# A change to a kernel

A Trainium2 kernel in raw Bass. Each change is traced through the code before it is run; then its result is given, and at the end why.

## The inputs

The reference program's inputs, by name, type and shape:

~~~text
x: float32 [8, 512, 32, 32]
L0_conv_Wq: float32 [512, 512]
L0_conv_bq: float32 [512]
L0_conv_Wk: float32 [512, 512]
L0_conv_bk: float32 [512]
L0_conv_Wv: float32 [512, 512]
L0_conv_bv: float32 [512]
L1_conv_weight: float32 [512, 512, 3, 3]
L1_conv_bias: float32 [512]
L1_conv_mask_weight: float32 [512]
L1_conv_filter: float32 [512, 1]
~~~

## The kernel

This version passes the check below. Parts that the changes do not touch are left out, as marked.

~~~python
# ... lines 1 to 4 stand in the diff
F16 = mybir.dt.float16
I32 = mybir.dt.int32
ALU = mybir.AluOpType
ACT = mybir.ActivationFunctionType
AX = mybir.AxisListType
P = 128
B, C, HW = 8, 512, 32
S = HW * HW
NC = C // P
HALF = 512
TOK = 128
D = 64
SEG = C // D
HPI = S // TOK
HPH = HALF // TOK
GRP = 16
WSCALE = 256.0
# ... lines 22 to 27 stand in the diff
UC = 192
UNIT_SLOTS = (1, 2, 4, 5)
UQ = B * len(UNIT_SLOTS)
PAIRS = B // 2
K8 = 2 * NC
PW = HW + 2
TJ = HW // 4
BLK = PW * (TJ + 1)
RK = 4 * BLK
NPOS = 6
U_AT = (0, 2, 3, 4, 5, 1)
VN = K8 * PW * TJ
B_Q, B_K, B_CONV, B_MASKW, B_FILT = 0, 4, 8, 12, 16
class Count:
    def __init__(self, per):
        self.n, self.per, self.i, self.entry = 0, per, None, 0
    def loop(self, i):
        self.i, self.entry = i, self.n
    def done(self, passes):
        assert self.n - self.entry == self.per, (self.n - self.entry, self.per)
        self.i, self.n = None, self.entry + self.per * passes
    def value(self):
        return self.n if self.i is None else self.i * self.per + self.n
def bank_turn(n, period, banks=3):
    left = (0, 4, 2)[period % banks]
    def bank_of(k):
        k %= period
        return k % banks if k < period - left else (k - period) % 2
    return bank_of(n), next(d for d in range(1, period) if bank_of(n - d) == bank_of(n))
def ring_items(u, nxt, prev, v_units, stat):
    first = sum(MAX_QUOTA[:u])
    tiles = [("max", first + k) for k in range(MAX_QUOTA[u])] if nxt else []
# ... lines 60 to 65 left out
    if prev and u == 2:
# ... lines 67 to 72 left out
def build(nc, x, wqT, wkT, wvT, chan, bv, wcu, const, out):
# ... lines 74 to 83 left out
    with top:
        def sem(name):
            return top.enter_context(nc.semaphore(name))
# ... lines 87 to 99 left out
        mwf = sb(top, "mwf", [P, NC], F32)
        ident = cst[:, C_ID:C_ID + P]
        grp = cst[:, C_GRP:C_GRP + P]
        ones = cst[:, C_ONE:C_ONE + D]
# ... lines 104 to 111 left out
        s1 = {n: sem(n) for n in (
            "w_loaded0", "w_loaded1", "w_hi_done", "w_split", "x_loaded", "x_first0", "x_first1", "x_first2",
            "x_first3", "xr_loaded0", "xr_loaded1", "kb_clear", "xn_ready", "xn_hi", "xn_split",
# ... lines 115 to 118 left out
        def statistics(dve, signal, step, cols):
# ... lines 120 to 124 left out
            def moments(k, half, src):
                chain(dve.bn_stats(bn[:, k, half], src))
# ... lines 127 to 131 left out
            def centre(src, release):
                chain(dve.tensor_copy(gmv[:, 0:cols].rearrange("p c k -> p (c k)"), src[:, 0:2 * cols]))
# ... lines 134 to 137 left out
                chain(dve.tensor_tensor(dm[:, 0:cols], dm[:, 0:cols], dm[:, 0:cols], ALU.mult))
            def finish(src, release):
                v, t0, t1, rs = ve[:, 0:cols], nt[:, 0, 0:cols], nt[:, 1, 0:cols], rstd[:, 0:cols]
                chain(dve.scalar_tensor_tensor(out=v, in0=src[:, 0:cols], scalar=EPS, in1=gmv[:, 0:cols, 1],
# ... lines 142 to 146 left out
                chain(dve.tensor_scalar(rs.bitcast(I32), t0.bitcast(I32), -1.0, MAGIC, ALU.mult, ALU.add))
                for _ in range(4):
                    sync()
                    chain(dve.tensor_tensor(t0, rs, rs, ALU.mult))
                    sync()
                    chain(dve.scalar_tensor_tensor(out=t1, in0=t0, scalar=-0.5, in1=v,
                                                   op0=ALU.mult, op1=ALU.mult))
                    sync()
                    chain(dve.scalar_tensor_tensor(out=rs, in0=t1, scalar=1.5, in1=rs,
                                                   op0=ALU.add, op1=ALU.mult))
                sync()
                chain(dve.scalar_tensor_tensor(out=nbias[:, 0:cols], in0=gmv[:, 0:cols, 0], scalar=-1.0, in1=rs,
                                               op0=ALU.mult, op1=ALU.mult))
# ... lines 160 to 162 left out
        _, STAT_AGG, STAT_DEV, STAT_STEPS = stat_steps(NC)
# ... lines 164 to 171 left out
        w_hi = sb(st1, "w_hi", [P, 3, NC, C], F16)
# ... lines 173 to 180 left out
        val, xr, k_a, q_a, k_b, q_b = ([] for _ in range(6))
        for half in range(2):
# ... lines 183 to 186 left out
            own = [(val, "val", [P, HPH, C], F32), (xr, "xr", [P, NC, HALF], F32)] + [
                (v, name, [P, SEG, HALF], F16) for v, name in ((k_a, "k_a"), (q_a, "q_a"), (k_b, "k_b"), (q_b, "q_b"))]
# ... lines 189 to 199 left out
        q_av, q_bv = ([v[half][:].rearrange("p (j e) t -> p e j t", e=2) for half in range(2)] for v in (q_a, q_b))
        stage = prob[:].rearrange("p (a k) n -> p a k n", a=2)
        PER_RING = HPI * (16 + 1 + 1) + 2 * HPH + 2
        def tokens(s):
            return s // HPH, slice((s % HPH) * TOK, (s % HPH + 1) * TOK)
# ... lines 205 to 215 left out
        v_ring2.append(sb(st2, "v_2", [P, 2, VN], F16))
        u_slab.append(sb(st2, "u_slab3", [P, 2, NC, C], F16))
        v_ring2.append(sb(st2, "v_3", [P, 2, VN], F16))
        m_sum = sb(st2, "m_sum", [P, 512], F32)
        m_dif = sb(st2, "m_dif", [P, 512], F32)
        y = sb(st2, "y", [P, NC, 4, 512], F32)
        res = [sb(st2, f"res{n}", [P, 2, S], F32) for n in range(2)]
        NV, NU = len(v_ring2), len(u_slab)
        r_k = r_mem[:, 0:K8 * RK].rearrange("p (q k h w) -> p k q h w", k=K8, q=4, h=PW)
        r_flat = r_mem[:, 0:K8 * RK].rearrange("p (q k n) -> p k q n", k=K8, q=4)
        r_row, r_left = (r_mem[:, lo:lo + K8 * RK].rearrange("p (r w) -> p r w", w=TJ + 1) for lo in (0, TJ))
        QR = K8 * PW
        d_of = [r_left[:, 3 * QR - 1:4 * QR - 1, 0:TJ]] + [r_row[:, q * QR:(q + 1) * QR, 0:TJ] for q in range(4)] \
            + [r_row[:, 0:QR, 1:TJ + 1]]
        rows, cols, wrow, wcol = (tab_mem[:, k] for k in range(4))
        rows, wrow = rows[:, :, 0:PW], wrow[:, :, 0:PW]
        mask_v = [v[:, 0:RK].rearrange("p (q n) -> p q n", q=4) for v in (t_a, t_b)]
        def v_view(v):
            return v.rearrange("p (k h w) -> p k h w", k=K8, h=PW)
        def v_rows(v):
            return v.rearrange("p (r w) -> p r w", w=TJ)
        s2 = {n: sem(n) for n in (
            "u_loaded0", "u_loaded1", "u_loaded2", "u_loaded3", "u_used", "tile_in0", "tile_in1", "stat2_step",
            "sum2_full", "sum2_free", "pad_clear", "mask_step", "tables", "r_normed", "mask_out", "mask_used",
            "relu_done", "v_step", "v_made", "v_cast", "v_split", "conv_full", "free0", "free1", "y_step",
            "final_done", "res_in0", "res_in1", "y_stored0", "y_stored1", "tile_stored0", "tile_stored1")}
        def bank_at(pos, co):
            return bank[4 * (pos % 2) + co]
        def free_sem(pos):
# ... lines 245 to 250 stand in the diff
            for c in range(NC):
                sp.dma_start(xr[0][:, c], x_img[0][:, c, 0:HALF]).then_inc(s1[f"x_first{c}"], 16)
                sp.dma_start(xs[:, c], x_img[0][:, c, HALF:S]).then_inc(s1[f"x_first{c}"], 16)
            sp.dma_start(cst[:], const).then_inc(s_const, 16)
            sp.dma_start(prm[:], chan).then_inc(s_const, 16)
            sp.dma_start(bv_row[:], bv.partition_broadcast(P)).then_inc(s_const, 16)
            for n, (k, w) in enumerate(((1, wkT), (0, wqT), (2, wvT))):
                if n == 2:
                    sp.wait_ge(s1["w_split"], 1)
                sp.dma_start(stage[:, n % 2], w.rearrange("(c p) n -> p c n", p=P)).then_inc(s1[f"w_loaded{n % 2}"], 16)
            for c in range(NC):
                sp.wait_ge(s1[f"x_first{c}"], 32)
            sp.sem_inc(s1["xr_loaded0"], 16)
            def move_qk(which, t, half, first=False):
                sp.wait_ge(s1["qk_split"], 2 + 8 * t + 4 * (which + 1))
                if not first:
                    sp.sem_inc(s_passed, 1)
                    sp.wait_ge(s1["exp_done"], 4 + 64 * (t - 1))
                hi_to = ((k_a, 0), (k_b, 0)) if which == 0 else ((q_a, 0), (q_a, D))
                lo_to = (k_a, D) if which == 0 else (q_b, 0)
                for e in range(2):
                    src = slice(e * D, (e + 1) * D)
                    for dst, p0 in hi_to:
                        sp.dma_start(dst[half][p0:p0 + D, e::2, :], qk_hi[src, which]).then_inc(s1["qk_moved"], 16)
                    dst, p0 = lo_to
                    sp.dma_start(dst[half][p0:p0 + D, e::2, :], qk_lo[src, which]).then_inc(s1["qk_moved"], 16)
            def send_shift(h, s):
                half, tok = tokens(s)
                sp.wait_ge(s1["shift_sent"], h + 1)
                sp.dma_start(q_b[half][D:D + 1, :, tok], shift[:, s % 2]).then_inc(s1["shift_row"], 16)
            def send_sums(h):
                sp.wait_ge(s1["den_out"], h + 1)
                for e in range(2):
                    sp.dma_start(den_col[e * D:(e + 1) * D], den_sb[e * D:e * D + 1].rearrange("a (p n) -> a p n", n=8))\
# ... lines 285 to 288 left out
                for e in range(2):
                    sp.dma_start(den_sb[e * D:(e + 1) * D], recip_row[e].partition_broadcast(D))\
# ... lines 291 to 328 left out
            def slot(img, s, prev=True, nxt=True, more=True, ahead=True):
                t = img * 2 + s // HPH
                r = s % HPH
# ... lines 332 to 355 left out
                if r == 1 and (s < HPH or more):
                    move_qk(0, t + 1, 1 - s // HPH)
                if r == 2 and (s < HPH or more):
                    move_qk(1, t + 1, 1 - s // HPH)
                if r == 1 and (s < HPH or more):
                    sp.wait_ge(s1["x1_stored"], 16 + 16 * t)
                    if s < HPH:
                        src = x_img[img][:, :, HALF:S]
                    else:
                        src = x_img[img + 1][:, :, 0:HALF]
                    sp.dma_start(xr[1 - s // HPH][:], src).then_inc(s1[f"xr_loaded{1 - s // HPH}"], 16)
                if prev:
# ... lines 368 to 381 left out
                if r == 0 and prev:
# ... lines 383 to 389 left out
            sp.wait_ge(s1["kb_clear"], 6)
            move_qk(0, 0, 0, first=True)
            move_qk(1, 0, 0, first=True)
# ... lines 393 to 395 left out
            slot(0, 0, prev=False)
# ... lines 397 to 456 left out
                                load_tile(pair + 1, 1 + ky)
                            if at == (1, 1):
                                load_tile(pair + 1, 4)
                                load_tile(pair + 1, 5)
                            if at == (2, 2):
                                load_tile(pair + 1, 6)
                                load_tile(pair + 1, 7)
            for co in range(NC):
                store_out(PAIRS - 1, co)
            for b in range(2):
                sp.wait_ge(s2[f"y_stored{b}"], 16 * (2 * PAIRS - 1))
                sp.wait_ge(s2[f"tile_stored{b}"], 16)
        @block.tensor
        def _(pe):
            ring = Count(PER_RING)
            def take():
                b, ago = bank_turn(ring.n, PER_RING)
                if ring.n >= ago:
                    pe.wait_ge(s1["ring_free"], ring.value() + 3 - ago)
                dst = v_ring[b]
                ring.n += 1
                return dst
            def stat_item(img, k):
                dst = take()
                pe.wait_ge(s_stat, img * STAT_STEPS + (STAT_AGG, STAT_DEV)[k])
                statistics_sum(pe, dst, k, NC).then_inc(s1["ring_full"], 1)
            def first_pair_stat(k):
                dst = take()
                pe.wait_ge(s2["stat2_step"], (S2_AGG, S2_DEV)[k])
# ... lines 486 to 492 stand in the diff
                    if which + j > 0:
                        pe.wait_ge(s1["qk_out"], 4 * which + j)
                else:
                    pe.wait_ge(s1["qk_out"], 8 * t + 4 * which + j + 1)
# ... lines 497 to 502 stand in the diff
            def project_value(t, half, g):
                pe.wait_ge(s1["xn_split"], 2 + 4 * (t + 1))
                dst = take()
                steps = [(a, b, c) for c in range(NC) for a, b in
                         ((xn_hi, w_hi), (xn_hi, w_lo), (xn_lo, w_hi))]
                for n, (a, b, c) in enumerate(steps):
                    mm = pe.matmul(dst[:], a[:, half, c, g * TOK:(g + 1) * TOK], b[:, 2, c],
                                   start=(n == 0), stop=(n == len(steps) - 1))
                mm.then_inc(s1["ring_full"], 1)
            def max_tile(s, m):
                half, tok = tokens(s)
                dst = take()
                pe.matmul(dst[:].rearrange("p (k t) -> p k t", t=TOK), q_a[half][:, m // 2, tok],
                          k_a[half][:, 4 * (m % 2):4 * (m % 2) + 4, tok],
                          start=True, stop=True).then_inc(s1["ring_full"], 1)
            def shift_item(h):
                dst = take()
                pe.wait_ge(s1["min_done"], h + 1)
                pe.matmul(dst[0:SEG, 0:TOK], nmin[:], ident, start=True, stop=True).then_inc(s1["ring_full"], 1)
            def den_item(h, par):
                dst = take()
                pe.wait_ge(s1["sum0"], 7 + 7 * (h + 1))
                pe.matmul(dst[0:D, :], ones, psum_acc[:, par, 0], start=True, stop=True)
                pe.wait_ge(s1["sum1"], 7 + 7 * (h + 1))
                pe.matmul(dst[D:P, :], ones, psum_acc[:, par, 1], start=True, stop=True).then_inc(s1["ring_full"], 1)
            def scores(h, s, u, part):
                half, tok = tokens(s)
                k_op, q_op = ((k_a, q_av), (k_b, q_bv))[part]
                for e in range(2):
# ... lines 532 to 538 left out
            def weigh(h, s, kc):
# ... lines 540 to 542 left out
                for e in range(2):
                    pe.wait_ge(s1["exp_done"], 4 + 16 * h + 2 * kc + e + 1)
                    pe.matmul(pv_bank[e * D:(e + 1) * D, :], val[s // HPH][:, s % HPH, kc * D:(kc + 1) * D],
# ... lines 546 to 548 left out
                weigh(h, s, 2 * n)
                weigh(h, s, 2 * n + 1)
            def slot(img, s, prev=True, nxt=True, more=True):
                h = img * HPI + s
                t = img * 2 + s // HPH
                r = s % HPH
                proj = r < 3 and (s < HPH or more)
                for u in range(UNITS):
                    items = ring_items(u, nxt, prev, proj and r == 2, stat_units(s, more))
                    def run(place):
                        for kind, a in items[place]:
                            if kind == "max":
                                max_tile((s + 1) % HPI, a)
                            elif kind == "value":
                                project_value(t + 1, 1 - s // HPH, a)
                            elif kind == "stat":
                                if more:
                                    stat_item(img + 1, a)
                                else:
                                    first_pair_stat(a)
                            elif kind == "shift":
                                shift_item(h + 1)
                            else:
                                den_item(h - 1, (s - 1) % 2)
                    if u == 0 and nxt and r == 3:
                        pe.wait_ge(s1["qk_moved"], 192 * (t + 2))
                    run("a")
                    scores(h, s, u, 0)
                    run("b")
                    if u == 0:
# ... lines 579 to 585 stand in the diff
                        weigh_pair(h - 1, (s - 1) % HPI, SEG // 2 - 1)
                    if u >= 2 and u % 2 == 0:
                        weigh_pair(h, s, u // 2 - 1)
            pe.sem_inc(s1["pv_done"], 8)
            pe.wait_ge(s_const, 48)
            stat_item(0, 0)
            stat_item(0, 1)
            for which in range(2):
                pe.wait_ge(s1["w_split"], which + 1)
                for j in range(NC):
                    project_qk(0, 0, which, j, first=True)
            pe.wait_ge(s1["w_split"], 3)
            for g in range(HPH):
                project_value(0, 0, g)
# ... lines 600 to 605 stand in the diff
                ring.loop(i)
                for s in range(1, HPI):
                    slot(i, s)
                slot(i + 1, 0)
            ring.done(B - 2)
            for s in range(1, HPI):
                slot(B - 2, s)
            slot(B - 1, 0)
            for s in range(1, HPI):
                slot(B - 1, s, nxt=s < HPI - 1, more=False)
            weigh_pair(B * HPI - 1, HPI - 1, SEG // 2 - 1)
            den_item(B * HPI - 1, 1)
            def group_sum(pair, k):
                pe.wait_ge(s2["stat2_step"], S2_STEPS * pair + (S2_AGG, S2_DEV)[k])
                pe.wait_ge(free_sem(k), freed(pair - 1, k, NC - 1))
                statistics_sum(pe, bank_at(k, NC - 1), k, K8).then_inc(s2["sum2_full"], 1)
            def filter_rows(pair, pos, ky, co):
                g = NPOS * pair + pos
                slab = u_slab[(3 * g + ky) % NU]
                image = v_view(v_ring2[g % NV][:, 0]), v_view(v_ring2[g % NV][:, 1])
                for n, (c, l, v) in enumerate((c, l, v) for c in range(NC) for l, v in ((0, 0), (0, 1), (1, 0))):
                    mm = pe.matmul(bank_at(pos, co)[:].rearrange("p (i n) -> p i n", i=2),
                                   slab[:, l, c, co * P:(co + 1) * P],
                                   image[v][:, 2 * c:2 * c + 2, ky:ky + HW].rearrange("p i h w -> p i (h w)"),
                                   start=(ky == 0 and n == 0), stop=(ky == 2 and n == 3 * NC - 1))
                return mm
            def bank_wait(pair, pos, co):
                g = NPOS * pair + pos
                if g >= 2:
# ... lines 635 to 666 left out
        def _(act):
            def normed(img, half, c, first=False):
# ... lines 669 to 671 left out
                if first:
                    dst = psum_acc[:, c // 2, c % 2]
                    if half == 1:
                        act.wait_ge(s1["xn_split"], k - 1)
                    src = xs[:, c] if half else xr[0][:, c]
                else:
                    act.wait_ge(s1["x_loaded"], 64 * img - 16 * (1 - half))
                    act.wait_ge(s1["xn_split"], img * 8 + k + 2)
                    src = xs[:, c]
                act.activation(dst[:], src, ACT.Identity,
                               bias=nbias[:, c:c + 1], scale=rstd[:, c:c + 1]).then_inc(s1["xn_ready"], 1)
                act.activation(xn_hi[:, half, c], src, ACT.Identity,
                               bias=nbias[:, c:c + 1], scale=rstd[:, c:c + 1]).then_inc(s1["xn_hi"], 1)
            def qk_evacuate(t, which, j, first=False):
                act.wait_ge(s1["qk_ready"], 8 * t + 4 * which + j + 1)
                act.wait_ge(s1["qk_split"], 8 * t + 4 * which + j + 1)
                col = (B_K, B_Q)[which] + j
                src = pv_bank if first and j % 2 else qk_bank
                act.activation(qk32[:, j % 2], src[:], ACT.Identity, bias=prm[:, col:col + 1],
                               scale=1.0 / WSCALE).then_inc(s1["qk_full"], 1)
                if j == 0 and not first:
                    act.wait_ge(s1["qk_moved"], 192 * t)
                act.activation(qk_hi[:, which, j], src[:], ACT.Identity, bias=prm[:, col:col + 1],
                               scale=1.0 / WSCALE).then_inc(s1["qk_out"], 1)
            def exp_tile(h, s, u, e):
# ... lines 697 to 699 left out
                act.activation(prob[:, (2 * u + e) % 8], sc_bank[bank_turn(s * 16 + 2 * u + e, 16 * HPI)[0]][:], ACT.Exp,
                               scale=float(D) ** -0.5).then_inc(s1["exp_done"], 1)
            def evacuate_pv(h):
                act.wait_ge(s1["pv_done"], 8 + 16 * (h + 1))
                act.wait_ge(s1["o_done"], h + 1)
                act.activation(pv_sb[:], pv_bank[:], ACT.Copy).then_inc(s1["pv_out"], 1)
            def unit_first(q):
                act.wait_ge(s1["u_in"], 16 * q + 16)
                act.activation(u_g[:], u_g[:], ACT.Copy, scale=WSCALE).then_inc(s1["u_act"], 1)
                act.wait_ge(s1["u_out0"], 16 * q + 16)
                act.wait_ge(s1["u_act"], 6 * q + 1)
                act.activation(u_w[0][:, :, 0], u_g[:, 0:2], ACT.Copy).then_inc(s1["u_act"], 1)
            def unit_second(q):
                act.wait_ge(s1["u_out1"], 16 * q + 16)
                act.wait_ge(s1["u_pool"], 9 + 9 * q + 4)
                act.activation(u_w[1][:, :, 0], u_t[:], ACT.Copy).then_inc(s1["u_act"], 1)
                act.activation(u_g[:, 2], u_g[:, 2], ACT.Copy, scale=2.0).then_inc(s1["u_act"], 1)
                act.activation(u_g[:, 1], u_g[:, 1], ACT.Copy, scale=4.0).then_inc(s1["u_act"], 1)
            def unit_third(q):
                act.wait_ge(s1["u_out2"], 16 * q + 16)
                act.wait_ge(s1["u_pool"], 9 + 9 * q + 8)
                act.activation(u_w[2][:, :, 0], u_t[:], ACT.Copy).then_inc(s1["u_act"], 1)
            def norm_tile(pair, n):
                c, i = n // 2, n % 2
                act.wait_ge(s2[f"tile_in{c % 2}"], 16 * (4 * pair + 2 + c // 2 + 1))
                act.activation(r_k[:, n, :, 1:HW + 1, 0:TJ].rearrange("p q h w -> p h w q"),
                               tile2[c % 2][:, i].rearrange("p (h w q) -> p h w q", h=HW, q=4),
                               ACT.Identity, bias=nbias[:, n:n + 1], scale=rstd[:, n:n + 1])\
                    .then_inc(s2["r_normed"], 1)
            def relu(pair, n):
                act.wait_ge(s2["mask_used"], K8 * pair + n + 1)
                v = r_flat[:, n]
                act.activation(v, v, ACT.Relu).then_inc(s2["relu_done"], 1)
            def cast_v(g):
                act.wait_ge(s2["v_made"], g + 1)
                if g >= NV:
                    act.wait_ge(s2["conv_full"], NC * (g - NV + 1))
                act.activation(v_ring2[g % NV][:, 0], v32[:], ACT.Copy).then_inc(s2["v_cast"], 1)
            def evacuate_first(pair, pos, co):
                g = NPOS * pair + pos
                act.wait_ge(s2["conv_full"], NC * g + co + 1)
                if pair > 0:
                    act.wait_ge(s2["final_done"], NC * (pair - 1) + co + 1)
                act.activation(y[:, co, pos], bank_at(pos, co)[:], ACT.Copy,
                               scale=(1.0 / 1024, -1.0 / 1536, 0.0, 1.0 / 6144)[pos]).then_inc(free_sem(pos), 1)
            def slot(img, s, prev=True, more=True):
                h = img * HPI + s
                t = img * 2 + s // HPH
                r = s % HPH
                for u in range(UNITS):
                    exp_tile(h, s, u, 0)
# ... lines 751 to 757 stand in the diff
                    if s in UNIT_SLOTS:
                        q = len(UNIT_SLOTS) * img + UNIT_SLOTS.index(s)
                        if u == 2:
                            unit_first(q)
                        if u == 4:
                            unit_second(q)
                        if u == 6:
                            unit_third(q)
                    if not more:
                        if s in (4, 5) and u >= 4:
                            if s == 4 and u == 4:
                                act.wait_ge(s2["stat2_step"], S2_STEPS)
                                act.wait_ge(s2["pad_clear"], 1)
                            norm_tile(0, (s - 4) * 4 + u - 4)
                        if s == 6 and u == 7:
                            relu(0, 0)
                        if s == 7 and u < 7:
                            relu(0, u + 1)
                        if s == 7 and u == 7:
                            act.wait_ge(s1["x1_stored"], 16 + 16 * (2 * B - 1))
                            cast_v(0)
# ... lines 779 to 784 stand in the diff
            for which in range(2):
                for j in range(NC):
# ... lines 787 to 792 stand in the diff
                    slot(i, s)
                slot(i + 1, 0)
            for s in range(1, HPI):
                slot(B - 2, s)
            slot(B - 1, 0)
            for s in range(1, HPI):
                slot(B - 1, s, more=False)
            evacuate_pv(B * HPI - 1)
            for n in range(3):
                act.wait_ge(s1[f"u_out{n}"], 16 + 16 * UQ)
            cast_v(1)
            act.wait_ge(s1["x1_stored"], 16 + 16 * 2 * B)
            cast_v(2)
            for pair in range(PAIRS):
                more = pair < PAIRS - 1
                g = NPOS * pair
                cast_v(g + 3)
                for co in range(NC):
                    evacuate_first(pair, 0, co)
                cast_v(g + 4)
                for co in range(NC):
                    evacuate_first(pair, 1, co)
                cast_v(g + 5)
                if more:
                    act.wait_ge(s2["stat2_step"], S2_STEPS * (pair + 2))
                    act.wait_ge(s2["v_made"], g + 6)
                    for n in range(K8):
                        norm_tile(pair + 1, n)
                for co in range(NC):
                    evacuate_first(pair, 3, co)
# ... lines 823 to 828 left out
        def _(pool):
# ... lines 830 to 835 left out
            def divide(h):
                pool.wait_ge(s1["pv_out"], 1 + h + 1)
                pool.wait_ge(s1["recip_in"], 32 * (h + 1))
                nc.gpsimd.tensor_tensor(den_sb[:], pv_sb[:], den_sb[:], ALU.mult).then_inc(s1["o_done"], 1)
# ... lines 840 to 875 left out
                    wcol[:, n].rearrange("p (q w) -> p q w", q=4).unsqueeze(2).broadcast_to(wide), ALU.subtract)\
                    .then_inc(s2["mask_out"], 1)
            def slot(img, s, prev=True, more=True):
                h = img * HPI + s
                for u in range(UNITS):
                    if not more:
                        if s == 4 and u == 0:
                            pool.wait_ge(s1["qk_moved"], 192 * 2 * B)
                            pool.wait_ge(s1["value_out"], B * HPI)
                            nc.gpsimd.memset(r_mem[:], 0.0).then_inc(s2["pad_clear"], 1)
                        if s == 6 and u >= 5:
                            mask_tile(0, u - 5)
                        if s == 7 and u < 5:
                            mask_tile(0, u + 3)
                    if u == 0 and prev:
                        add_tile(h - 1, (s - 1) % HPI, SEG - 1)
                    if u >= 2:
                        add_tile(h, s, u - 1)
                    if u == 6 and prev:
                        divide(h - 1)
                    if u == 7 and prev:
                        if s % HPH == 1:
                            pool.wait_ge(s1[f"xr_loaded{s // HPH}"], 16 * (img + 1))
                        residual(h - 1, (s - 1) % HPI)
                    if s in UNIT_SLOTS:
                        q = len(UNIT_SLOTS) * img + UNIT_SLOTS.index(s)
                        if u == 3:
                            unit_first(q)
                        if u == 5:
# ... lines 905 to 916 stand in the diff
            slot(0, 0, prev=False)
            with pool.Fori(0, B - 2) as i:
                for s in range(1, HPI):
                    slot(i, s)
                slot(i + 1, 0)
            for s in range(1, HPI):
                slot(B - 2, s)
            slot(B - 1, 0)
            for s in range(1, HPI):
                slot(B - 1, s, more=False)
            add_tile(B * HPI - 1, HPI - 1, SEG - 1)
            divide(B * HPI - 1)
            residual(B * HPI - 1, HPI - 1)
            for pair in range(1, PAIRS):
                for n in range(K8):
                    mask_tile(pair, n)
        @block.vector
        def _(dve):
            ring = Count(PER_RING)
            step = Count(STAT_STEPS)
            def item():
                dve.wait_ge(s1["ring_full"], ring.value() + 1)
                src = v_ring[bank_turn(ring.n, PER_RING)[0]]
                ring.n += 1
                return src
            step2 = Count(0)
            moments, aggregate, centre, finish = statistics(dve, s_stat, step, NC)
            moments2, aggregate2, centre2, finish2 = statistics(dve, s2["stat2_step"], step2, K8)
            def split_norm(img, half, c, first=False):
                src = psum_acc[:, c // 2, c % 2] if first else xn32[:]
# ... lines 947 to 949 left out
                dve.tensor_tensor(xn_lo[:, half, c], src, xn_hi[:, half, c], ALU.subtract)\
                    .then_inc(s1["xn_split"], 1)
            def split_qk(t, which, j):
                n = 8 * t + 4 * which + j
                dve.wait_ge(s1["qk_full"], n + 1)
                dve.wait_ge(s1["qk_out"], 1 + n + 1)
                dve.tensor_tensor(qk_lo[:, which, j], qk32[:, j % 2], qk_hi[:, which, j], ALU.subtract)\
                    .then_inc(s1["qk_split"], 1)
# ... lines 958 to 963 left out
            def max_item(h, m):
                src = item()
                if m == 0:
                    dve.wait_ge(s1["min_done"], h)
                dve.tensor_reduce(nmax[:, m // 2, m % 2:m % 2 + 1], src[:], AX.X, ALU.max, negate=True)\
# ... lines 969 to 972 left out
            def shift_item(h, s):
                src = item()
                if s > 0:
                    dve.wait_ge(s1["shift_row"], 16 * (h - 1))
                dve.tensor_scalar(shift[:, s % 2], src[0:SEG, 0:TOK], 0.125, None, ALU.mult)\
# ... lines 978 to 980 left out
            def value_item(h, half, g):
                src = item()
                dve.scalar_tensor_tensor(out=val[half][:, g], in0=src[:], scalar=1.0 / WSCALE, in1=bv_row[:],
                                         op0=ALU.mult, op1=ALU.add).then_inc(s1["value_out"], 1)
                dve.wait_ge(s1["value_out"], h + 1)
                dve.sem_inc(s1["ring_free"], 1)
            def den_item(h):
                src = item()
                dve.wait_ge(s1["resid_done"], h + 1)
                dve.tensor_copy(den_sb[:], src[:]).then_inc(s1["den_out"], 1)
# ... lines 991 to 996 left out
            def stat_item(img, k):
                src = item()
                (centre, finish)[k](src, s1["ring_free"])
            def first_pair_stat(k):
                src = item()
                (centre2, finish2)[k](src, s1["ring_free"])
# ... lines 1003 to 1027 left out
            def make_tables():
                sync()
                chain(dve.tensor_tensor(wrow, rows, table(C_ROWI, PW), ALU.mult))
                chain(dve.tensor_tensor(wcol, cols, table(C_COLI, 4 * (TJ + 1)), ALU.mult))
# ... lines 1032 to 1039 left out
                for a in range(2):
                    chain(dve.tensor_tensor(mxy[:, a], mxy[:, a], mxy[:, 3], ALU.mult))
                sync()
                chain(dve.tensor_scalar(mxy[:, 0:2], mxy[:, 0:2], 1.0, float(HW), ALU.max, ALU.min))
# ... lines 1044 to 1046 left out
                chain(dve.tensor_scalar(mxy[:, 0:2], mxy[:, 0:2], 2.0 / (HW - 1), -1.0 - 2.0 / (HW - 1),
                                        ALU.mult, ALU.add))
# ... lines 1049 to 1053 left out
                for w in (wrow, wcol):
                    chain(dve.scalar_tensor_tensor(out=w, in0=w, scalar=-1.0, in1=w,
                                                   op0=ALU.mult, op1=ALU.max))
                sync()
                for w, n in ((wrow, PW), (wcol, 4 * (TJ + 1))):
                    w4 = w.rearrange("p (c i) w -> p c i w", i=2)
                    chain(dve.tensor_tensor(w4, w4, mwf[:].unsqueeze(2).unsqueeze(3).broadcast_to([P, NC, 2, n]),
                                            ALU.mult))
                sync()
                chain(dve.tensor_scalar(wrow, wrow, -1.0, 1.0, ALU.mult, ALU.add))
                sync()
                dve.sem_inc(s2["tables"], 1)
            def mask_tile(pair, n):
                dve.wait_ge(s2["mask_out"], K8 * pair + n + 1)
                v = r_flat[:, n]
                dve.scalar_tensor_tensor(out=v, in0=mask_v[n % 2], scalar=-1.0, in1=v,
                                         op0=ALU.max, op1=ALU.mult).then_inc(s2["mask_used"], 1)
# ... lines 1071 to 1073 left out
            def blend(out, a, f, b):
                return dve.scalar_tensor_tensor(out=v_rows(out), in0=a, scalar=f, in1=b, op0=ALU.mult, op1=ALU.add)
# ... lines 1076 to 1113 left out
            def add_m(out, m, f, other):
                return dve.scalar_tensor_tensor(out=out, in0=m, scalar=f, in1=other, op0=ALU.mult, op1=ALU.add)
            def evacuate(pair, pos, co):
# ... lines 1117 to 1139 left out
                else:
                    dve.wait_ge(s2["y_step"], ystep.n)
                    add_m(y3, m, 1.0 / WSCALE, y3).then_inc(free_sem(5), 1)
# ... lines 1143 to 1150 left out
            def slot(img, s, prev=True, nxt=True, more=True, ahead=True):
                h = img * HPI + s
                t = img * 2 + s // HPH
                r = s % HPH
                proj = r < 3 and (s < HPH or more)
                for u in range(UNITS):
                    if not more:
# ... lines 1158 to 1161 left out
                        if s == 4 and u == 7:
                            chain(dve.tensor_scalar(mwf[:], prm[:, B_FILT:B_FILT + NC], 1.0, None, ALU.is_equal))
                            sync()
                            chain(dve.tensor_tensor(mwf[:], mwf[:], prm[:, B_MASKW:B_MASKW + NC], ALU.mult))
# ... lines 1166 to 1177 left out
                        aggregate()
                    items = ring_items(u, nxt, prev, proj and r == 2, stat_units(s, more))
                    for place in "abcd":
                        if place == "c":
                            if s in (2, 6) and more and u in (2, 4, 6):
                                split_norm(img + 1, s // HPH, u // 2 - 1)
                            if s in (3, 7) and more and u == 0:
                                split_norm(img + 1, s // HPH, 3)
                        if place == "d" and u == 0 and prev:
                            add_tile(h - 1, (s - 1) % HPI, SEG - 1)
                        if place == "d" and u >= 2:
                            add_tile(h, s, u - 1)
                        if place == "d" and u in (1, 2) and (s == 0 and ahead or s == 1 and more):
                            if u == 1:
                                dve.wait_ge(s1["x_loaded"], 64 * img + 16 * (s + 1))
                            for c in (0, 1) if u == 1 else (2, 3):
                                moments(c, s, xs[:, c])
                        for kind, a in items[place]:
                            if kind == "max":
                                max_item(h + 1, a)
                            elif kind == "value":
                                value_item(4 * (t + 1) + a, 1 - s // HPH, a)
                            elif kind == "stat":
                                if more:
                                    stat_item(img + 1, a)
                                else:
                                    first_pair_stat(a)
                            elif kind == "shift":
                                shift_item(h + 1, s + 1)
# ... lines 1207 to 1213 stand in the diff
                                split_qk(t + 1, 0, 3)
                            if u in (2, 4, 6):
                                split_qk(t + 1, 1, u // 2 - 1)
                        if r == 2 and u == 0:
                            split_qk(t + 1, 1, 3)
                    if u == 4 and prev:
# ... lines 1220 to 1225 stand in the diff
                moments(c, 1, xs[:, c])
            aggregate()
            dve.wait_ge(s_const, 48)
# ... lines 1229 to 1238 stand in the diff
                if n == 0:
                    for c in range(NC):
                        split_norm(0, 0, c, first=True)
                if n == 1:
                    split_qk(0, 0, 0)
            for n in range(1, 2 * NC):
                split_qk(0, n // NC, n % NC)
            for g in range(HPH):
                split_norm(0, 1, g, first=True)
# ... lines 1248 to 1253 stand in the diff
                ring.loop(i)
                step.loop(i)
                for s in range(1, HPI):
                    slot(i, s)
                slot(i + 1, 0)
            ring.done(B - 2)
            step.done(B - 2)
            for s in range(1, HPI):
                slot(B - 2, s, ahead=False)
            slot(B - 1, 0, ahead=False)
            for s in range(1, HPI):
                slot(B - 1, s, nxt=s < HPI - 1, more=False)
            add_tile(B * HPI - 1, HPI - 1, SEG - 1)
            den_item(B * HPI - 1)
            split_v(0, 0)
            make_v(0, 1)
            invert_sums(B * HPI - 1)
            split_v(0, 1)
            make_v(0, 2)
            split_v(0, 2)
            for pair in range(PAIRS):
                more = pair < PAIRS - 1
                if pair > 0:
                    for co in range(NC):
                        evacuate(pair - 1, 5, co)
                        if co < 2:
                            final(pair - 1, co)
                    split_v(pair, 2)
                make_v(pair, 3)
# ... lines 1283 to 1325 left out
def constants(np):
    c = np.zeros((P, C_END), np.float32)
    c[:, C_ID:C_ID + P] = np.eye(P)
    c[:, C_GRP:C_GRP + P] = np.kron(np.eye(P // GRP), np.full((GRP, GRP), 1.0 / GRP))
    c[:, C_ONE:C_ONE + D] = 1.0
    lin = np.linspace(-1.0, 1.0, HW)
    c[:, C_ROWI + 1:C_ROWI + 1 + HW] = np.arange(1, HW + 1)
    c[:, C_ROWP + 1:C_ROWP + 1 + HW] = lin
    for q in range(4):
        lo = q * (TJ + 1)
        c[:, C_COLI + lo:C_COLI + lo + TJ] = np.arange(1, HW + 1)[q::4]
        c[:, C_COLP + lo:C_COLP + lo + TJ] = lin[q::4]
    return c
def kernel(**inputs):
    import numpy as np
    import concourse.bacc as bacc
    from concourse.bass_utils import run_bass_kernel_spmd
    a = {k: np.asarray(v) for k, v in inputs.items()}
    column = [a[k].reshape(NC, P).T for k in
              ("L0_conv_bq", "L0_conv_bk", "L1_conv_bias", "L1_conv_mask_weight", "L1_conv_filter")]
    arrays = {
# ... lines 1347 to 1350 left out
        "chan": np.concatenate(column, axis=1),
# ... lines 1352 to 1354 left out
        "const": constants(np),
    }
    arrays = {k: np.ascontiguousarray(v) for k, v in arrays.items()}
# ... lines 1358 to 1364 left out
~~~

## The check

Each version is built for the chip and then run in the instruction-level simulator with its race detector on. The run must end, and the outputs must be finite and agree with the reference within bounds. A version can fail by a data race, a semaphore race, a deadlock, NaN or inf, wrong values, a read of memory that it has not written, or a refusal by the build. The simulator fills memory that was never written with NaN and refuses most reads of bytes that still belong to an earlier tile.

## Change 1, to the kernel above

~~~diff
--- before.py
+++ after.py
@@ -1,4 +1,5 @@
 from contextlib import ExitStack
+import numpy as np
 import concourse.bass as bass
 from concourse import mybir
 F32 = mybir.dt.float32
@@ -22,6 +23,7 @@
 EPS = 1e-5
 ROUND = 12582912.0
 MAGIC = float(0x5F3759DF)
+EIGHTS = float(np.array([8.0, 8.0], np.float16).view(np.float32)[0])
 UNITS = SEG
 MAX_QUOTA = [2, 3, 3, 3, 3, 2, 0, 0]
 C_ID, C_GRP, C_ONE, C_ROWI, C_ROWP, C_COLI, C_COLP, C_END = 0, 128, 256, 320, 354, 388, 424, 460
@@ -245,6 +247,8 @@
             return s2[f"free{pos % 2}"]
         def freed(pair, pos, co):
             return 12 * pair + 4 * (pos // 2) + co + 1
+        def words(v):
+            return v[:].rearrange("p u t -> p (u t)").bitcast(F32)
         block = top.enter_context(nc.Block())
         @block.sync
         def _(sp):
@@ -486,7 +490,8 @@
                 statistics_sum(pe, dst, k, K8).then_inc(s1["ring_full"], 1)
             def project_qk(t, half, which, j, first=False):
                 w = 1 - which
-                pe.wait_ge(s1["xn_split"], 2 + 4 * (t + 1))
+                if not first:
+                    pe.wait_ge(s1["xn_split"], 2 + 4 * (t + 1))
                 dst = qk_bank
                 if first:
                     dst = (qk_bank, pv_bank)[j % 2]
@@ -497,6 +502,8 @@
                 steps = [(a, b, c) for c in range(NC) for a, b in
                          ((w_hi, xn_hi), (w_hi, xn_lo), (w_lo, xn_hi))]
                 for n, (a, b, c) in enumerate(steps):
+                    if first and n % 3 == 0:
+                        pe.wait_ge(s1["xn_split"], 2 + c + 1)
                     mm = pe.matmul(dst[:], a[:, w, c, j * P:(j + 1) * P], b[:, half, c],
                                    start=(n == 0), stop=(n == len(steps) - 1))
                 mm.then_inc(s1["qk_ready"], 1)
@@ -579,7 +586,7 @@
                         pe.wait_ge(s1["shift_row"], 16 * (h + 1))
                     scores(h, s, u, 1)
                     run("c")
-                    if proj and r < 2 and u % 2:
+                    if proj and r < 2 and u % 2 and (prev or s):
                         project_qk(t + 1, 1 - s // HPH, r, u // 2)
                     run("d")
                     if u == 0 and prev:
@@ -600,6 +607,8 @@
             pe.wait_ge(s1["qk_moved"], 192)
             for m in range(16):
                 max_tile(0, m)
+                if m % 4 == 1:
+                    project_qk(1, 1, 0, m // 4)
             shift_item(0)
             slot(0, 0, prev=False)
             with pe.Fori(0, B - 2) as i:
@@ -751,7 +760,7 @@
                     exp_tile(h, s, u, 1)
                     if u == 0 and prev:
                         evacuate_pv(h - 1)
-                    if r < 2 and u % 2 and (s < HPH or more):
+                    if r < 2 and u % 2 and (s < HPH or more) and (prev or s):
                         qk_evacuate(t + 1, r, u // 2)
                     if s in (2, 6) and more and u % 2:
                         normed(img + 1, s // HPH, u // 2)
@@ -779,6 +788,11 @@
             act.sem_inc(s1["exp_done"], 4)
             act.sem_inc(s1["qk_out"], 1)
             act.sem_inc(s1["pv_out"], 1)
+            act.wait_ge(s1["kb_clear"], 4)
+            act.activation(mwf[D:P], k_b[0][D:P, 0, 0:NC], ACT.Identity)
+            act.wait_ge(s1["w_loaded0"], 16)
+            act.activation(w_hi[:, 1].rearrange("p c n -> p (c n)"), stage[:, 0].rearrange("p c n -> p (c n)"),
+                           ACT.Copy, scale=WSCALE).then_inc(s1["w_hi_done"], 1)
             act.wait_ge(s_const, 48)
             for c in range(NC):
                 normed(0, 0, c, first=True)
@@ -787,6 +801,8 @@
                     qk_evacuate(0, which, j, first=True)
             for c in range(NC):
                 normed(0, 1, c, first=True)
+            for j in range(NC):
+                qk_evacuate(1, 0, j)
             slot(0, 0, prev=False)
             with act.Fori(0, B - 2) as i:
                 for s in range(1, HPI):
@@ -905,12 +921,11 @@
                             unit_second(q)
                         if u == 7:
                             unit_third(q)
-            for half in range(2):
-                nc.gpsimd.memset(k_b[half][D:P], 0.0).then_inc(s1["kb_clear"], 1)
-                nc.gpsimd.memset(q_b[half][D:P], 0.0).then_inc(s1["kb_clear"], 1)
+            for v in (k_b[0], q_b[0]):
+                nc.gpsimd.memset(words(v)[D:P], 0.0).then_inc(s1["kb_clear"], 1)
             pool.wait_ge(s1["kb_clear"], 4)
             for half in range(2):
-                nc.gpsimd.memset(k_b[half][D:D + 1], 8.0).then_inc(s1["kb_clear"], 1)
+                nc.gpsimd.memset(words(k_b[half])[D:D + 1], EIGHTS).then_inc(s1["kb_clear"], 1)
             pool.sem_inc(s1["sum1"], 7)
             pool.sem_inc(s1["u_pool"], 9)
             pool.sem_inc(s1["resid_done"], 1)
@@ -1207,7 +1222,7 @@
                             else:
                                 den_item(h - 1)
                     if s < HPH or more:
-                        if r == 0 and u in (2, 4, 6):
+                        if r == 0 and u in (2, 4, 6) and (prev or s):
                             split_qk(t + 1, 0, u // 2 - 1)
                         if r == 1:
                             if u == 0:
@@ -1220,6 +1235,8 @@
                         invert_sums(h - 1)
             for name, credit in (("ring_free", 2), ("sum0", 7), ("o_done", 1), ("qk_split", 2), ("xn_split", 2)):
                 dve.sem_inc(s1[name], credit)
+            for v in (k_b[1], q_b[1]):
+                dve.memset(words(v)[D:P], 0.0).then_inc(s1["kb_clear"], 1)
             for c in range(NC):
                 dve.wait_ge(s1[f"x_first{c}"], 32)
                 moments(c, 0, xr[0][:, c])
@@ -1229,10 +1246,12 @@
             stat_item(0, 0)
             stat_item(0, 1)
             for n, k in enumerate((1, 0, 2)):
-                dve.wait_ge(s1[f"w_loaded{n % 2}"], 16 * (n // 2 + 1))
+                if n:
+                    dve.wait_ge(s1[f"w_loaded{n % 2}"], 16 * (n // 2 + 1))
                 hi, lo = (t_[:, k].rearrange("p c n -> p (c n)") for t_ in (w_hi, w_lo))
                 src = stage[:, n % 2].rearrange("p c n -> p (c n)")
-                dve.tensor_scalar(hi, src, WSCALE, None, ALU.mult).then_inc(s1["w_hi_done"], 1)
+                if n:
+                    dve.tensor_scalar(hi, src, WSCALE, None, ALU.mult).then_inc(s1["w_hi_done"], 1)
                 dve.wait_ge(s1["w_hi_done"], n + 1)
                 dve.scalar_tensor_tensor(out=lo, in0=src, scalar=WSCALE, in1=hi,
                                          op0=ALU.mult, op1=ALU.subtract).then_inc(s1["w_split"], 1)
@@ -1248,6 +1267,8 @@
                 value_item(g, 0, g)
             for m in range(16):
                 max_item(0, m)
+                if m in (6, 10, 14):
+                    split_qk(1, 0, m // 4 - 1)
             shift_item(0, 0)
             slot(0, 0, prev=False)
             with dve.Fori(0, B - 2) as i:
~~~

### Trace

1. The diff, hunk by hunk.
- Imports numpy. Adds `EIGHTS`, two fp16 8.0 values packed in one fp32 word. Adds `words(v)`, a flat F32 view of a `[P, SEG, HALF]` F16 tile.
- PE `project_qk`: with `first`, one `xn_split` wait per chunk c replaces the wait for all chunks.
- PE, ACT and DVE slots: t=1, which=0 projection, evacuation and split are skipped in slot(0,0). They move into the 16 `max_tile`/`max_item` trips (`qk_bank`, `qk32`, `qk_out`, `qk_full`, `qk_split`).
- ACT preamble: waits `kb_clear` 4, runs an activation from `k_b[0][D:P, 0, 0:NC]` into `mwf[D:P]`, then makes `w_hi[:, 1]` from `stage[:, 0]`.
- Pool clears only `k_b[0]`, `q_b[0]`; DVE clears `k_b[1]`, `q_b[1]`; the rows of 8.0 are now written as F32 words.
- DVE weight loop: n=0 loses its `w_loaded0` wait and its `tensor_scalar`.

2. Word views. A row of k_b is 8*512 = 4096 F16 values, or 2048 F32 words. `EIGHTS` has bits 0x48004800, an ordinary finite fp32, so every half word reads back as fp16 8.0. Memsets on partitions 64..127 and on partition 64 are SBUF writes, legal on both GpSimd and VectorE. The values match the old ones.

3. Per-chunk wait. `xn_split` starts with credit 2, and `split_norm(0, 0, c)` adds one each, so chunk c is ready at 2 + c + 1: c=0 needs 3, c=3 needs 6. `if first and n % 3 == 0` precedes the three matmuls of each c, and `steps` has c as its outer loop. The n=0 `w_split` increment comes before the splits on DVE, and PE waits `w_split` 1 before which=0, whose weight index is w = 1, the one made at n=0. This closes.

4. Weight split. Could DVE read `stage[:, 0]` before the load lands? ACT does `act.wait_ge(s1["w_loaded0"], 16)`, then the activation increments `w_hi_done` to 1. DVE waits `w_hi_done` n+1 = 1 before its subtract, so the load is ordered through ACT. At n=1 DVE's own increment follows that wait and makes 2; at n=2 it makes 3. No other increment can meet these waits. SP reloads `stage[:, 0]` only after `w_split` 1, which follows both readers.

5. Moved projections, counts. `qk_out` is 1 + 8 = 9 after t=0. `project_qk(1, 1, 0, j)` waits 8 + j + 1: 9, 10, 11, 12 at m = 1, 5, 9, 13. ACT's `qk_evacuate(1, 0, j)` waits `qk_split` 9 + j; credit 2 plus 8 gives 10, so j=0 and j=1 go at once. j=2 needs 11, from DVE's split after m=6; j=3 needs 12, from the split after m=10. The split after m=6 needs `qk_full` 9, which is ACT j=0, from PE's project after m=1. The split after m=10 needs ACT j=1, from the project after m=5. PE's j=3 project after m=13 needs `qk_out` 12, which is ACT j=2 and depends only on the split after m=6. No cycle forms; the three ring banks do not include `qk_bank`.

6. Moved projections, remainder. `m // 4 - 1` for m = 6, 10, 14 gives 0, 1, 2. The fourth split stays at r == 1, u == 0 as `split_qk(t + 1, 0, 3)`. With `(prev or s)` only slot(0,0) is skipped, since all other calls have prev true. ACT at j=0 waits `qk_moved` 192 before overwriting `qk_hi`; SP's two `move_qk` calls make 12 DMAs of 16 = 192. xn_split must reach 2 + 8 = 10, which the `split_norm(0, 1, g)` loop supplies beforehand. This is consistent.

7. The clears. Four increments come from two engines, two from Pool and two from DVE, each on its own memset. Pool waits 4 before it writes the rows of 8.0, which take the count to 6; a value of 4 therefore needs all four clears. SP's wait for 6 covers both rows of 8.0. DVE's memsets precede every long wait on its queue, so Pool and ACT do not stall there. The semaphore itself is sound.

8. The new ACT access. The lines are:
`act.wait_ge(s1["kb_clear"], 4)`
`act.activation(mwf[D:P], k_b[0][D:P, 0, 0:NC], ACT.Identity)`
The bytes read are partitions 64..127, F16 elements 0..3 of segment 0. They were written by Pool's zero memset, so they are not uninitialised. Does anything else write them near this point? On Pool:
`pool.wait_ge(s1["kb_clear"], 4)`
`nc.gpsimd.memset(words(k_b[half])[D:D + 1], EIGHTS).then_inc(s1["kb_clear"], 1)`
With half = 0 this writes partition 64, all 2048 words, which includes elements 0..3 of segment 0. ACT's slice starts at D, not D + 1, so partition 64 is in both.

9. Is there an order between those two? Both engines are released by the same value, 4. The ACT activation carries no `then_inc`, so Pool cannot wait for it, and Pool has no further wait between. ACT does not wait for 5 or 6, so the read is not ordered after the write either. The Trainium skill's overview page states that engines run their own streams in parallel, ordered only by semaphores, and that unsynchronised access to one memory is a hazard. The read and the write of `k_b[0]` partition 64 therefore stay unordered on every schedule. That `mwf` is scratch here makes the value harmless but not the access pair.

10. The `mwf` write. DVE rewrites `mwf` only at s == 4, u == 7 of the last image, after many waits on later ACT increments. That write is ordered, as ACT is strict FIFO by the skill's PSUM page, so this side adds no conflict.

11. Weighing. Counts, the projection pipeline and the weight split close. One pair does not: ACT reads `k_b[0][64, 0, 0:4]` while Pool may write 8.0 there, both released by `kb_clear` 4. It sits in the preamble, on every run, before any value could be wrong. The forecast is a data race reported by the detector.

Verdict before the run: it fails with a data race (chance of passing: 5 in 100).

### Result

The version failed with a data race.

~~~text
RaceCondition: Single-core race (core 0)
WRITE(k_b0) without proper synchronization with prior op READ(k_b0) which is Activation instruction #1, but this WRITE is only synchronized with Activation instructions through #0.
Prior Instruction I-9558 : ACT Activation wait:S[kb_clear]>=4 out=[dt.float32@mwf_set+256:[[4, 64], [1, 4]]] in=[dt.float16@k_b0_set+262144:[[4096, 64], [1, 4]], 0, 1, 0] func=ActivationFunctionType.Identity 
Current Instruction I-12551 :  PL Memset wait:S[kb_clear]>=4 out=[dt.float32@k_b0_set+131072:[[2048, 1], [1, 2048]]] mode=Const constant=1207977984  update:S[kb_clear]++1
Prior Instruction Traceback:
  File 
~~~

## Trying a fix

Steps 8 and 9 found this fault. The message's prior READ is Activation instruction #1 into `mwf_set+256`; its WRITE is Pool's half 0 memset, constant 1207977984. Both wait for `kb_clear` 4. ACT must instead wait for 6, the count after both `EIGHTS` memsets.

~~~diff
--- before.py
+++ after.py
@@ -789,5 +789,5 @@
             act.sem_inc(s1["qk_out"], 1)
             act.sem_inc(s1["pv_out"], 1)
-            act.wait_ge(s1["kb_clear"], 4)
+            act.wait_ge(s1["kb_clear"], 6)
             act.activation(mwf[D:P], k_b[0][D:P, 0, 0:NC], ACT.Identity)
             act.wait_ge(s1["w_loaded0"], 16)
~~~

Six counts all the clears and both rows of 8.0, so ACT's read follows every early write of that slice. No deadlock arises: Pool reaches 6 after its own and DVE's first memsets, and neither needs ACT. Later `move_qk` writes to `k_b` stay below partition 64. The `mwf` write is covered by the later `w_hi_done`. The remaining risk is a hidden fault in the moved projections, whose counts close on recount. Chance of passing: 88 in 100.

The patched version passed the check.

The run confirms that the wait for 6 clears the message and the preamble still finishes; it does not test the projection hunks alone, nor was the patched version run on a chip. The patch cures the fault and gives up ACT's overlap with Pool's two row memsets. "ACT must instead wait for 6" is too strong: half 0's memset is the first to follow the four clears and makes 5, so a wait for 5 would order the read after it, or Pool could wait on ACT's `w_hi_done` 1 (neither was run).

## Why change 1 failed

The rule, from the Trainium skill's overview and the message, is that engines are ordered only by semaphores: a start value that two engines share puts neither one's access before the other's. The kernel before the change had the row write but not this ACT read.

On a chip the read would return 0 or 8.0 into `mwf`, which DVE rewrites whole at `s == 4`, u 7, before the printed reads. So the printed lines show no harm to the output (not run).

The trace in hindsight. Steps 8 and 9 decided it, and their cause is right.

Step 5 is false in "depends only on the split after m=6": `qk_evacuate(1, 0, 2)` also waits `qk_ready` 8 + 2 + 1 = 11, from PE's projection after m=9. No cycle follows. Its "j=0 and j=1 go at once" holds for `qk_split` alone: they also wait `qk_ready` 9 and 10, from the projections after m=1 and m=5. Step 9's "so Pool cannot wait for it" goes too far: ACT's next activation increments `w_hi_done`, which Pool could wait on but does not. Step 1 is false where it moves evacuation into the 16 max trips: ACT has its own loop, `for j in range(NC): qk_evacuate(1, 0, j)`.

Step 5's claim that the ring banks exclude `qk_bank` rests on left-out lines. The patched version's pass, with the projection hunks unchanged, settles the doubts of steps 3 to 7 for the simulator alone.

To carry over. When a change adds a read of a buffer on another engine, list every write to each partition of the slice. For each one, check that semaphores put the read after the write's completion or the write after the read's completion. A shared start value does neither.
